# A change to a kernel

A Trainium2 kernel in Tile. Each change is traced through the code before it is run; then its result is given, and at the end why.

## The inputs

From the reference program:

~~~python
kernel_name = 'mk_adj_resnorm_d2_adj_512_8be6e3'
def setup_inputs(seed: int = 0):
    np.random.seed(seed)
    _w = jnp.asarray
    def _rec_inputs():
        import jax
        import jax.numpy as jnp
        _gk = jax.random.key(seed)
        x = -0.001547 + 1.001 * jax.random.normal(jax.random.fold_in(_gk, 1), (128, 128, 512), jnp.float32)
        _w = (1.0 + jnp.arange(128, dtype=jnp.float32)) ** -0.5
        _w = _w / _w.mean()
        _pij = jnp.clip(0.125 * _w[:, None] * _w[None, :], 0.0, 1.0)
        _a = jax.random.uniform(jax.random.fold_in(_gk, 2), (128, 128)) < _pij
        _a = jnp.logical_or(_a, jnp.swapaxes(_a, -1, -2))
        _a = jnp.logical_or(_a, jnp.eye(128, dtype=bool))
        _af = _a.astype(jnp.float32)
        _af = _af * jax.random.uniform(jax.random.fold_in(_gk, 3), (128, 128), jnp.float32, 0.05, 0.237401)
        adj = _af
        return x, adj
    x, adj = _rec_inputs()
    def _L0_gnn_setup():
        import jax, jax.numpy as jnp
        import numpy as np
        key = jax.random.key(seed)
        k1, k2, k3, k4 = jax.random.split(key, 4)
        B, D, N = (4, 128, 512)
        scale = 1.0 / np.sqrt(2 * D)
        x = jax.random.normal(k1, (B, D, N), dtype=jnp.float32)
        W1 = jax.random.normal(k2, (D, D), dtype=jnp.float32) * scale
        W2 = jax.random.normal(k3, (D, D), dtype=jnp.float32) * scale
        b = jax.random.normal(k4, (D,), dtype=jnp.float32) * scale
        return {'x': x, 'W1': W1, 'W2': W2, 'b': b}
    _L0_gnn_all = _L0_gnn_setup()
    _L0_gnn_in = {k: v for k, v in _L0_gnn_all.items() if k in ('b', )}
    del _L0_gnn_all
    def _L1_gnn_setup():
        import jax, jax.numpy as jnp
        import numpy as np
        B, N, D, H = (16, 1025, 512, 8)
        LN_EPS = 1e-05
        def _make_mask(key, n):
            n_proto = n - 1
            adj = jax.random.bernoulli(key, 0.03, (n_proto, n_proto)).astype(jnp.float32)
            adj = jnp.clip(adj + adj.T + jnp.eye(n_proto, dtype=jnp.float32), 0.0, 1.0)
            mask = jnp.zeros((n, n), dtype=jnp.float32)
            mask = mask.at[0, :].set(1.0).at[:, 0].set(1.0)
            mask = mask.at[1:, 1:].set(adj)
            return mask
        key = jax.random.key(seed)
        ks = jax.random.split(key, 7)
        s = 1.0 / np.sqrt(D)
        return {'x': jax.random.normal(ks[0], (B, N, D), dtype=jnp.float32), 'w_qkv': jax.random.uniform(ks[1], (D, 3 * D), dtype=jnp.float32, minval=-s, maxval=s), 'w_proj': jax.random.uniform(ks[2], (D, D), dtype=jnp.float32, minval=-s, maxval=s), 'b_proj': jnp.zeros((D,), dtype=jnp.float32), 'ln_gamma': jnp.ones((D,), dtype=jnp.float32), 'ln_beta': jnp.zeros((D,), dtype=jnp.float32), 'attn_mask': _make_mask(ks[3], N)}
    _L1_gnn_all = _L1_gnn_setup()
    _L1_gnn_in = {k: v for k, v in _L1_gnn_all.items() if k in ('w_qkv', 'w_proj', 'b_proj', 'ln_gamma', 'ln_beta', )}
    del _L1_gnn_all
    return {
        "x": x,
        "adj": adj,
        "L0_gnn_b": _L0_gnn_in["b"],
        "L1_gnn_w_qkv": _L1_gnn_in["w_qkv"],
        "L1_gnn_w_proj": _L1_gnn_in["w_proj"],
        "L1_gnn_b_proj": _L1_gnn_in["b_proj"],
        "L1_gnn_ln_gamma": _L1_gnn_in["ln_gamma"],
        "L1_gnn_ln_beta": _L1_gnn_in["ln_beta"],
    }
~~~

## The kernel

This version passes the check below.

~~~python
from contextlib import ExitStack
import concourse.bass as bass
import concourse.tile as tile
from concourse import mybir
from concourse.bass import ds, ts
from concourse.masks import make_identity
from concourse._compat import with_exitstack
F32 = mybir.dt.float32
AF = mybir.ActivationFunctionType
ALU = mybir.AluOpType
AX = mybir.AxisListType
@with_exitstack
def kernel_body(
    ctx: ExitStack,
    tc: tile.TileContext,
    x: bass.AP,
    adj: bass.AP,
    l0_b: bass.AP,
    w_qkv: bass.AP,
    w_proj: bass.AP,
    b_proj: bass.AP,
    ln_gamma: bass.AP,
    ln_beta: bass.AP,
    out: bass.AP,
):
    nc = tc.nc
    B, P, D = x.shape
    H = 8
    HD = D // H
    KC = D // P
    G = 4
    GT = G * P
    HT = GT // 2
    HE = D // 2
    NG = B // G
    NP = H // 2
    Q = 4
    QS = P // Q
    LA = 10
    EPS = 1e-5
    SCALE = HD ** -0.5
    const = ctx.enter_context(tc.tile_pool(name="const", bufs=1))
    sb = ctx.enter_context(tc.tile_pool(name="sb", bufs=1))
    small = ctx.enter_context(tc.tile_pool(name="small", bufs=4))
    dram = ctx.enter_context(tc.tile_pool(name="dram", bufs=3, space=bass.MemoryType.DRAM))
    psum = ctx.enter_context(tc.tile_pool(name="psum", bufs=1, space=bass.MemoryType.PSUM))
    pin = tc.keep_in_program_order
    def pe(*args, **kwargs):
        pin(nc.tensor.matmul(*args, **kwargs))
    def tt(eng, dst, a, b, op):
        pin(eng.tensor_tensor(dst, a, b, op))
    adj_sb = const.tile([P, P], F32, name="adj_sb")
    nc.sync.dma_start(out=adj_sb, in_=adj)
    bias0 = const.tile([P, 1], F32, name="bias0")
    nc.sync.dma_start(out=bias0, in_=l0_b.unsqueeze(1))
    xs = {}
    def load(f):
        t = sb.tile([P, D], F32, tag="x", name=f"x_{f}", bufs=4)
        pin(nc.sync.dma_start(out=t, in_=x[f]))
        xs[f] = t
    for f in range(3):
        load(f)
    ident = const.tile([P, P], F32, name="ident")
    make_identity(nc, ident)
    mhalf = const.tile([P, 1], F32, name="mhalf")
    nc.gpsimd.memset(mhalf, -0.5)
    adjT = const.tile([P, P], F32, name="adjT")
    pt0 = psum.tile([P, P], F32, tag="pa", name="pt0")
    pin(nc.tensor.transpose(pt0, adj_sb, ident))
    nc.vector.tensor_copy(adjT, pt0)
    mask = const.tile([P, P], F32, name="mask")
    nc.vector.tensor_scalar(mask, adj_sb, 0.0, -3.0e38, ALU.is_equal, ALU.mult)
    def weight(name, src, col1, col2, width):
        w = const.tile([P, 7, 2, width], F32, name=name)
        rows = src.rearrange("(d c p) e -> d p c e", d=2, p=P)
        for i, d, col in ((0, 0, col1), (3, 0, col2), (1, 1, col1), (2, 1, col2)):
            nc.scalar.dma_start(out=w[:, i], in_=rows[d, :, :, ds(col, width)])
        b11, b21, b22, b12 = (w[:, i] for i in range(4))
        nc.gpsimd.tensor_tensor(w[:, 4], b12, b11, ALU.subtract)
        nc.gpsimd.tensor_tensor(w[:, 6], b22, b12, ALU.subtract)
        nc.gpsimd.tensor_tensor(w[:, 5], b22, w[:, 4], ALU.subtract)
        nc.gpsimd.tensor_tensor(w[:, 3], b21, w[:, 5], ALU.subtract)
        return w
    wqk = weight("wqk", w_qkv, 0, D, D)
    wv = weight("wv", w_qkv, 2 * D, 2 * D + HE, HE)
    wp = weight("wp", w_proj, 0, HE, HE)
    bp_bc = const.tile([P, D], F32, name="bp_bc")
    ga_bc = const.tile([P, D], F32, name="ga_bc")
    be_bc = const.tile([P, D], F32, name="be_bc")
    for t, src in ((be_bc, ln_beta), (bp_bc, b_proj), (ga_bc, ln_gamma)):
        nc.scalar.dma_start(out=t, in_=src.partition_broadcast(P))
    class Unit:
        def __init__(self, name, lefts, mm, out):
            self.name, self.lefts, self.mm, self.out = name, lefts, mm, out
            self.banks, self.snaps = {}, {}
        def product(self, i):
            bank, first = {1: (1, True), 6: (1, False), 7: (1, False), 2: (2, True),
                           5: (3, True), 3: (3, False), 4: (4, True)}[i]
            if first:
                self.banks[bank] = psum.tile(
                    [P, 2, HT], F32, tag=f"b{bank}", name=f"b{bank}_{self.name}"
                )
            self.mm(self.banks[bank], i - 1, self.lefts[i], first)
        def snap(self, k):
            t = sb.tile([P, 2, HT], F32, tag=f"u{k}", name=f"u{k}_{self.name}")
            pin(nc.scalar.copy(t, self.banks[1]))
            self.snaps[k] = t
        def result(self, half, col):
            bank, k = {(0, 0): (2, 1), (0, 1): (3, 2), (1, 0): (4, 3), (1, 1): (3, 3)}[half, col]
            pin(
                nc.vector.tensor_tensor(
                    self.out[half, col], self.banks[bank], self.snaps[k], ALU.add
                )
            )
    def left_sums(name, a11, a12, a21, a22):
        s = [
            sb.tile([P, 2, HT], F32, tag=f"{name[0]}s{k}", name=f"s{k}_{name}") for k in range(1, 5)
        ]
        return dict(zip((1, 2, 3, 4, 5, 6, 7), (a11, a12, s[3], a22, s[0], s[1], s[2]))), (
            (s[0], a21, a22, ALU.add),
            (s[1], s[0], a11, ALU.subtract),
            (s[2], a11, a21, ALU.subtract),
            (s[3], a12, s[1], ALU.subtract),
        )
    def run_sums(sums):
        for dst, a, b, op in sums:
            tt(nc.gpsimd, dst, a, b, op)
    def weight_stationary(w, cols):
        def mm(bank, i, left, first):
            for k in range(2):
                for c in range(2):
                    pe(
                        bank[:, k],
                        lhsT=w[:, i, c, ds(cols + k * P, P)],
                        rhs=left[:, c],
                        start=first and k == 0 and c == 0,
                        stop=True,
                        skip_group_check=True,
                    )
        return mm
    def tokens_stationary(w):
        def mm(bank, i, left, first):
            for k in range(2):
                for c in range(2):
                    pe(
                        bank[:, k],
                        lhsT=left[:, c, ts(k, P)],
                        rhs=w[:, i, c],
                        start=first and k == 0 and c == 0,
                        stop=True,
                        skip_group_check=True,
                    )
        return mm
    stat_of = {}
    def bn(src, mv, k):
        st = small.tile([P, 6], F32, tag="st", name=f"st_{k}_{mv.name}")
        pin(nc.vector.bn_stats(st, src))
        pin(nc.vector.bn_aggr(mv[:, k], st))
    def finish_stats(mv, keys):
        if not keys:
            return
        cols = slice(min(k for k, _ in keys), max(k for k, _ in keys) + 1)
        n = cols.stop - cols.start
        rs = small.tile([P, 3], F32, tag="rs", name=f"rs_{mv.name}")
        pin(nc.gpsimd.tensor_scalar(rs[:, cols], mv[:, cols, 1], EPS, None, ALU.add))
        tt(nc.gpsimd, rs[:, cols], rs[:, cols], mhalf.to_broadcast([P, n]), ALU.pow)
        sh = small.tile([P, 3], F32, tag="sh", name=f"sh_{mv.name}")
        pin(
            nc.vector.scalar_tensor_tensor(
                sh[:, cols], mv[:, cols, 0], -1.0, rs[:, cols], ALU.mult, ALU.mult
            )
        )
        for k, key in keys:
            stat_of[key] = rs[:, k : k + 1], sh[:, k : k + 1]
    def normalize(dst, src, key):
        rs, sh = stat_of.pop(key)
        pin(nc.scalar.activation(dst, src, AF.Identity, bias=sh, scale=rs))
    pas, rr, x1s, xts, x1T, spill = {}, {}, {}, {}, {}, {}
    def l0_mm(f):
        pas[f] = psum.tile([P, D], F32, tag="pa", name=f"pa_{f}")
        pe(pas[f], lhsT=adjT, rhs=xs[f], start=True, stop=True)
    def l0_max(f):
        amax = small.tile([P, 1], F32, tag="amax", name=f"amax_{f}")
        pin(nc.vector.tensor_reduce(amax, pas.pop(f), AX.X, ALU.max))
        rr[f] = small.tile([P, 1], F32, tag="r", name=f"r_{f}")
        pin(nc.vector.tensor_scalar(rr[f], amax, bias0, 0.0, ALU.add, ALU.max))
    def l0_add(f):
        pin(nc.scalar.activation(xs[f], xs[f], AF.Identity, bias=rr.pop(f)))
    def l0_norm(f):
        x1s[f] = sb.tile([P, D], F32, tag="x1", name=f"x1_{f}", bufs=2)
        normalize(x1s[f], xs.pop(f), ("y", f))
    def l0_transpose(f):
        g, j = divmod(f, G)
        if j == 0:
            xts[g] = sb.tile([P, Q, KC, G, QS], F32, tag="xt", name=f"xt_{g}")
        pin(
            nc.vector.transpose(
                xts[g][:, :, :, j].rearrange("p q c b -> p c q b"),
                x1s[f].rearrange("p (c q a) -> p c q a", c=KC, q=Q),
            )
        )
    def l0_move(g, part):
        if part == 0:
            x1T[g] = sb.tile([P, KC, G, Q, QS], F32, tag="x1T", name=f"x1T_{g}", bufs=2)
        for i in range(2 * part, 2 * part + 2):
            for q in range(Q):
                pin(
                    nc.sync.dma_start(
                        out=x1T[g][ds(q * QS, QS), :, :, i], in_=xts[g][ds(i * QS, QS), q]
                    )
                )
    def l0_spill(f):
        t = x1s.pop(f)
        tt(nc.gpsimd, t, t, be_bc, ALU.add)
        spill[f] = dram.tile([P, D], F32, tag="spill", name=f"spill_{f}", bufs=24)
        pin(nc.sync.dma_start(out=spill[f], in_=t))
    x_lefts, qk, vs = {}, {}, {}
    def x_sums(g):
        t = x1T.pop(g).rearrange("p c j i b -> p c (j i b)")
        blocks = [t[:, ds(2 * d, 2), ds(h * HT, HT)] for h in range(2) for d in range(2)]
        x_lefts[g], sums = left_sums(f"x_{g}", *blocks)
        run_sums(sums)
    def qk_unit(g, q):
        for h in range(2):
            qk[g, q, h] = sb.tile([P, 2, 2, HT], F32, tag="qk", name=f"qk_{g}_{q}_{h}", bufs=6)
        out = {(h, c): qk[g, q, h][:, c] for h in range(2) for c in range(2)}
        return Unit(f"qk_{g}_{q}", x_lefts[g], weight_stationary(wqk, 2 * q * P), out)
    def v_unit(g):
        for h in range(2):
            vs[g, h] = sb.tile([P, 2, D], F32, tag="v", name=f"v_{g}_{h}", bufs=3)
        out = {(h, c): vs[g, h][:, :, ds(c * HE, HE)] for h in range(2) for c in range(2)}
        return Unit(f"v_{g}", x_lefts.pop(g), tokens_stationary(wv), out)
    pss, prob, psums, pT, pos, oT = {}, {}, {}, {}, {}, {}
    def place(b):
        g, j = divmod(b, G)
        return g, j // 2, j % 2
    def scores(b):
        g, h, jj = place(b)
        pss[b] = [
            psum.tile([P, NP, P], F32, tag=f"pss{par}", name=f"pss{par}_{b}") for par in range(2)
        ]
        for pr in range(NP):
            for par in range(2):
                t = qk[g, pr // 2, h][ds(par * HD, HD), :, pr % 2, ts(jj, P)]
                pe(pss[b][par][:, pr], lhsT=t[:, 0], rhs=t[:, 1], start=True, stop=True)
    def softmax_max(b):
        s = sb.tile([P, 2, NP, P], F32, tag="s", name=f"s_{b}")
        for par in range(2):
            pin(
                nc.vector.scalar_tensor_tensor(
                    s[:, par],
                    pss[b][par],
                    SCALE,
                    mask.unsqueeze(1).to_broadcast([P, NP, P]),
                    ALU.mult,
                    ALU.add,
                )
            )
        del pss[b]
        prob[b] = s.rearrange("p a h m -> p (a h) m")
        nmax = small.tile([P, H], F32, tag="nmax", name=f"nmax_{b}")
        pin(nc.vector.tensor_reduce(nmax, prob[b], AX.X, ALU.max, negate=True))
        return nmax
    def softmax_exp(b, nmax):
        psums[b] = small.tile([P, H], F32, tag="sums", name=f"sums_{b}")
        for i in range(H):
            pin(
                nc.scalar.activation(
                    prob[b][:, i],
                    prob[b][:, i],
                    AF.Exp,
                    bias=nmax[:, i : i + 1],
                    accum_out=psums[b][:, i : i + 1],
                )
            )
    def softmax_div(b):
        rec = small.tile([P, H], F32, tag="rec", name=f"rec_{b}")
        pin(nc.vector.reciprocal(rec, psums.pop(b)))
        p = prob[b]
        tt(nc.vector, p, p, rec.unsqueeze(2).to_broadcast([P, H, P]), ALU.mult)
    def prob_transpose(b):
        u = sb.tile([P, Q, H, QS], F32, tag="pu", name=f"pu_{b}")
        pin(
            nc.vector.transpose(
                u.rearrange("p q h b -> p h q b"),
                prob.pop(b).rearrange("p h (q a) -> p h q a", q=Q),
            )
        )
        return u
    def prob_move(b, u):
        hop = dram.tile([Q, QS, Q, H * QS], F32, tag="hop", name=f"hop_{b}")
        pin(
            nc.sync.dma_start(
                out=hop.rearrange("i a q f -> (i a) (q f)"), in_=u.rearrange("p q h b -> p (q h b)")
            )
        )
        pT[b] = sb.tile([P, Q, H, QS], F32, tag="pT", name=f"pT_{b}")
        for q in range(Q):
            pin(
                nc.sync.dma_start(
                    out=pT[b][ds(q * QS, QS)].rearrange("a i h b -> a i (h b)"),
                    in_=hop[:, :, q].rearrange("i a f -> a i f"),
                )
            )
    def attend(b):
        g, h, jj = place(b)
        v, t = vs[g, h], pT.pop(b)
        pos[b] = psum.tile([P, NP, P], F32, tag="po", name=f"po_{b}")
        for pr in range(NP):
            for par in range(2):
                pe(
                    pos[b][ds(par * HD, HD), pr],
                    lhsT=v[:, jj, ds((2 * pr + par) * HD, HD)],
                    rhs=t[:, :, par * NP + pr],
                    start=True,
                    stop=True,
                )
    def attend_copy(b):
        g, h, jj = place(b)
        if jj == 0:
            oT[g, h] = sb.tile([P, KC, HT], F32, tag="oT", name=f"oT_{g}_{h}", bufs=3)
        pin(nc.scalar.copy(oT[g, h][:, :, ts(jj, P)], pos.pop(b)))
    o_lefts, os_ = {}, {}
    def o_sums(g):
        blocks = [oT[g, h][:, ds(2 * d, 2)] for h in range(2) for d in range(2)]
        o_lefts[g], sums = left_sums(f"o_{g}", *blocks)
        run_sums(sums)
    def o_unit(g):
        for h in range(2):
            os_[g, h] = sb.tile([P, 2, D], F32, tag="o", name=f"o_{g}_{h}", bufs=3)
        out = {(h, c): os_[g, h][:, :, ds(c * HE, HE)] for h in range(2) for c in range(2)}
        return Unit(f"o_{g}", o_lefts.pop(g), tokens_stationary(wp), out)
    zs, xr = {}, {}
    def o_of(b):
        g, h, jj = place(b)
        return os_[g, h][:, jj]
    def tail_bias(b):
        tt(nc.gpsimd, o_of(b), o_of(b), bp_bc, ALU.add)
    def tail_reload(b):
        xr[b] = sb.tile([P, D], F32, tag="xr", name=f"xr_{b}", bufs=2)
        pin(nc.sync.dma_start(out=xr[b], in_=spill.pop(b)))
    def tail_inner(b):
        zs[b] = sb.tile([P, D], F32, tag="z", name=f"z_{b}", bufs=2)
        normalize(zs[b], o_of(b), ("o", b))
    def tail_residual(b):
        tt(nc.gpsimd, zs[b], zs[b], ga_bc, ALU.mult)
        tt(nc.gpsimd, zs[b], zs[b], o_of(b), ALU.add)
        tt(nc.gpsimd, zs[b], zs[b], xr.pop(b), ALU.add)
    def tail_outer(b):
        z = zs.pop(b)
        normalize(z, z, ("z", b))
        pin(nc.sync.dma_start(out=out[b], in_=z))
    units = {}
    for g in range(NG):
        units[G * (g - 1)] = (qk_unit, g, 0)
        units[G * (g - 1) + 1] = (qk_unit, g, 1)
        units[G * (g - 1) + 2] = (v_unit, g)
        units[G * (g + 1) + 3 if g < NG - 1 else B + 2] = (o_unit, g)
    TL = 2 * G + 1
    batch_at = lambda step: [step - TL] if 0 <= step - TL < B else []
    ok = lambda b: 0 <= b < B
    before = None
    for s in range(-LA, B + TL + 2):
        g, j = divmod(s, G)
        f = s + LA
        cur = None
        if s in units:
            make, *which = units[s]
            cur = make(*which)
        ta, tb, tcs = batch_at(s), batch_at(s - 1), batch_at(s - 2)
        mv = small.tile([P, 3, 2], F32, tag="mv", name=f"mv_{s + LA}")
        keys = []
        if ok(s):
            scores(s)
        if ok(f):
            l0_mm(f)
        if before:
            before.snap(3)
            before.result(1, 1)
        for b in tcs:
            tail_outer(b)
        if s > -LA and ok(f + 2):
            load(f + 2)
        for b in ta:
            tail_bias(b)
            tail_reload(b)
        if ok(f - 1):
            l0_norm(f - 1)
        for b in tb:
            tail_inner(b)
        if ok(s):
            nmax = softmax_max(s)
        if before:
            before.result(1, 0)
        for b in tb:
            tail_residual(b)
        if cur:
            cur.product(1)
            cur.snap(1)
            cur.product(2)
        if ok(s):
            softmax_exp(s, nmax)
        if cur:
            cur.result(0, 0)
        if ok(f):
            l0_max(f)
            l0_add(f)
        if ok(f - 1):
            l0_transpose(f - 1)
        if before:
            before.product(3)
            before.result(0, 1)
        if ok(f - 1):
            if (f - 1) % G == G - 1:
                l0_move((f - 1) // G, 0)
            l0_spill(f - 1)
        if ok(s - 1):
            attend(s - 1)
            attend_copy(s - 1)
        if j == 1 and 0 <= g - 1 < NG:
            o_sums(g - 1)
        if j == 3 and 0 <= g + 2 < NG:
            x_sums(g + 2)
        if cur:
            cur.product(6)
            cur.snap(2)
            cur.product(5)
        for b in ta:
            bn(o_of(b), mv, 1)
            keys.append((1, ("o", b)))
        if ok(s):
            softmax_div(s)
            u = prob_transpose(s)
            prob_move(s, u)
        if ok(f - 1) and (f - 1) % G == G - 1:
            l0_move((f - 1) // G, 1)
        if cur:
            cur.product(4)
            cur.product(7)
        for b in tb:
            bn(zs[b], mv, 2)
            keys.append((2, ("z", b)))
        if ok(f):
            bn(xs[f], mv, 0)
            keys.append((0, ("y", f)))
        finish_stats(mv, keys)
        before = cur
_INS = [
    "x",
    "adj",
    "L0_gnn_b",
    "L1_gnn_w_qkv",
    "L1_gnn_w_proj",
    "L1_gnn_b_proj",
    "L1_gnn_ln_gamma",
    "L1_gnn_ln_beta",
]
_OUTS = [((128, 128, 512), "float32")]
def kernel(**inputs):
    import numpy as _np
    import concourse.bacc as _bacc
    import concourse.tile as _tile
    from concourse import mybir as _mybir
    from concourse.bass_utils import run_bass_kernel_spmd as _run
    nc = _bacc.Bacc("TRN2", target_bir_lowering=False, num_devices=1)
    arrays, args = {}, []
    for name in _INS:
        a = _np.ascontiguousarray(inputs[name])
        arrays[f"in_{name}_dram"] = a
        args.append(
            nc.dram_tensor(
                f"in_{name}_dram", a.shape, _mybir.dt.from_np(a.dtype), kind="ExternalInput"
            ).ap()
        )
    for i, (shape, dtype) in enumerate(_OUTS):
        dt = _mybir.dt.from_np(_np.dtype(dtype))
        args.append(nc.dram_tensor(f"out_{i}_dram", shape, dt, kind="ExternalOutput").ap())
    with _tile.TileContext(nc) as tc:
        kernel_body(tc, *args)
    r = _run(nc, [arrays], core_ids=[0])
    got = tuple(r.results[0][f"out_{i}_dram"] for i in range(len(_OUTS)))
    return got[0]
~~~

## The check

Each version is built for the chip and then run in the instruction-level simulator with its race detector on. The run must end, and the outputs must be finite and agree with the reference within bounds. A version can fail by a data race, a semaphore race, a deadlock, NaN or inf, wrong values, a read of memory that it has not written, or a refusal by the build. The simulator fills memory that was never written with NaN and refuses most reads of bytes that still belong to an earlier tile. Tile gives a tile its slot at its first write; tiles of one tag take their slots in the order in which the code first writes them, while other ready work may be reordered; a deadlock over slots is found when the kernel is built.

## Change 1, to the kernel above

~~~diff
--- before.py
+++ after.py
@@ -50,45 +50,59 @@
     def tt(eng, dst, a, b, op):
         pin(eng.tensor_tensor(dst, a, b, op))
     adj_sb = const.tile([P, P], F32, name="adj_sb")
-    nc.sync.dma_start(out=adj_sb, in_=adj)
+    pin(nc.sync.dma_start(out=adj_sb, in_=adj))
     bias0 = const.tile([P, 1], F32, name="bias0")
-    nc.sync.dma_start(out=bias0, in_=l0_b.unsqueeze(1))
+    pin(nc.sync.dma_start(out=bias0, in_=l0_b.unsqueeze(1)))
+    def broadcast(name, src):
+        t = const.tile([P, D], F32, name=name)
+        pin(nc.scalar.dma_start(out=t, in_=src.partition_broadcast(P)))
+        return t
+    be_bc = broadcast("be_bc", ln_beta)
+    bp_bc = broadcast("bp_bc", b_proj)
+    ga_bc = broadcast("ga_bc", ln_gamma)
     xs = {}
+    FIRST = ("x", "x", "x", "x", "z", "z", "xr", "xr")
     def load(f):
-        t = sb.tile([P, D], F32, tag="x", name=f"x_{f}", bufs=4)
+        tag = FIRST[f] if f < len(FIRST) else "x"
+        t = sb.tile([P, D], F32, tag=tag, name=f"x_{f}", bufs=4 if tag == "x" else 2)
         pin(nc.sync.dma_start(out=t, in_=x[f]))
         xs[f] = t
-    for f in range(3):
+    def weight_load(w, src, col1, col2, cols, width):
+        rows = src.rearrange("(d c p) e -> d p c e", d=2, p=P)
+        for i, d, col in ((0, 0, col1), (3, 0, col2), (1, 1, col1), (2, 1, col2)):
+            pin(
+                nc.sync.dma_start(
+                    out=w[:, i, :, ds(cols, width)], in_=rows[d, :, :, ds(col + cols, width)]
+                )
+            )
+    def weight_sums(w, cols, width):
+        t = w[:, :, :, ds(cols, width)]
+        b11, b21, b22, b12 = (t[:, i] for i in range(4))
+        tt(nc.gpsimd, t[:, 4], b12, b11, ALU.subtract)
+        tt(nc.gpsimd, t[:, 6], b22, b12, ALU.subtract)
+        tt(nc.gpsimd, t[:, 5], b22, t[:, 4], ALU.subtract)
+        tt(nc.gpsimd, t[:, 3], b21, t[:, 5], ALU.subtract)
+    WQK = [P, 7, 2, D]
+    wqk = sb.tile(WQK, F32, tag="wqk", name="wqk")
+    wv = const.tile([P, 7, 2, HE], F32, name="wv")
+    wp = const.tile([P, 7, 2, HE], F32, name="wp")
+    for f in range(4):
+        load(f)
+    weight_load(wqk, w_qkv, 0, D, 0, HE)
+    load(4)
+    weight_load(wqk, w_qkv, 0, D, HE, HE)
+    for f in range(5, 8):
         load(f)
     ident = const.tile([P, P], F32, name="ident")
     make_identity(nc, ident)
     mhalf = const.tile([P, 1], F32, name="mhalf")
-    nc.gpsimd.memset(mhalf, -0.5)
+    pin(nc.gpsimd.memset(mhalf, -0.5))
     adjT = const.tile([P, P], F32, name="adjT")
-    pt0 = psum.tile([P, P], F32, tag="pa", name="pt0")
+    pt0 = psum.tile([P, P], F32, tag="po", name="pt0")
     pin(nc.tensor.transpose(pt0, adj_sb, ident))
-    nc.vector.tensor_copy(adjT, pt0)
+    pin(nc.vector.tensor_copy(adjT, pt0))
     mask = const.tile([P, P], F32, name="mask")
-    nc.vector.tensor_scalar(mask, adj_sb, 0.0, -3.0e38, ALU.is_equal, ALU.mult)
-    def weight(name, src, col1, col2, width):
-        w = const.tile([P, 7, 2, width], F32, name=name)
-        rows = src.rearrange("(d c p) e -> d p c e", d=2, p=P)
-        for i, d, col in ((0, 0, col1), (3, 0, col2), (1, 1, col1), (2, 1, col2)):
-            nc.scalar.dma_start(out=w[:, i], in_=rows[d, :, :, ds(col, width)])
-        b11, b21, b22, b12 = (w[:, i] for i in range(4))
-        nc.gpsimd.tensor_tensor(w[:, 4], b12, b11, ALU.subtract)
-        nc.gpsimd.tensor_tensor(w[:, 6], b22, b12, ALU.subtract)
-        nc.gpsimd.tensor_tensor(w[:, 5], b22, w[:, 4], ALU.subtract)
-        nc.gpsimd.tensor_tensor(w[:, 3], b21, w[:, 5], ALU.subtract)
-        return w
-    wqk = weight("wqk", w_qkv, 0, D, D)
-    wv = weight("wv", w_qkv, 2 * D, 2 * D + HE, HE)
-    wp = weight("wp", w_proj, 0, HE, HE)
-    bp_bc = const.tile([P, D], F32, name="bp_bc")
-    ga_bc = const.tile([P, D], F32, name="ga_bc")
-    be_bc = const.tile([P, D], F32, name="be_bc")
-    for t, src in ((be_bc, ln_beta), (bp_bc, b_proj), (ga_bc, ln_gamma)):
-        nc.scalar.dma_start(out=t, in_=src.partition_broadcast(P))
+    pin(nc.vector.tensor_scalar(mask, adj_sb, 0.0, -3.0e38, ALU.is_equal, ALU.mult))
     class Unit:
         def __init__(self, name, lefts, mm, out):
             self.name, self.lefts, self.mm, self.out = name, lefts, mm, out
@@ -122,9 +136,9 @@
             (s[2], a11, a21, ALU.subtract),
             (s[3], a12, s[1], ALU.subtract),
         )
-    def run_sums(sums):
+    def run_sums(sums, eng=None):
         for dst, a, b, op in sums:
-            tt(nc.gpsimd, dst, a, b, op)
+            tt(eng or nc.gpsimd, dst, a, b, op)
     def weight_stationary(w, cols):
         def mm(bank, i, left, first):
             for k in range(2):
@@ -151,33 +165,30 @@
                         skip_group_check=True,
                     )
         return mm
+    NC = 6
     stat_of = {}
     def bn(src, mv, k):
         st = small.tile([P, 6], F32, tag="st", name=f"st_{k}_{mv.name}")
         pin(nc.vector.bn_stats(st, src))
         pin(nc.vector.bn_aggr(mv[:, k], st))
     def finish_stats(mv, keys):
-        if not keys:
+        n = len(keys)
+        if n == 0:
             return
-        cols = slice(min(k for k, _ in keys), max(k for k, _ in keys) + 1)
-        n = cols.stop - cols.start
-        rs = small.tile([P, 3], F32, tag="rs", name=f"rs_{mv.name}")
-        pin(nc.gpsimd.tensor_scalar(rs[:, cols], mv[:, cols, 1], EPS, None, ALU.add))
-        tt(nc.gpsimd, rs[:, cols], rs[:, cols], mhalf.to_broadcast([P, n]), ALU.pow)
-        sh = small.tile([P, 3], F32, tag="sh", name=f"sh_{mv.name}")
-        pin(
-            nc.vector.scalar_tensor_tensor(
-                sh[:, cols], mv[:, cols, 0], -1.0, rs[:, cols], ALU.mult, ALU.mult
-            )
-        )
-        for k, key in keys:
+        sh = small.tile([P, NC], F32, tag="sh", name=f"sh_{mv.name}")
+        pin(nc.vector.tensor_scalar(sh[:, :n], mv[:, :n, 0], -1.0, None, ALU.mult))
+        rs = small.tile([P, NC], F32, tag="rs", name=f"rs_{mv.name}")
+        pin(nc.gpsimd.tensor_scalar(rs[:, :n], mv[:, :n, 1], EPS, None, ALU.add))
+        tt(nc.gpsimd, rs[:, :n], rs[:, :n], mhalf.to_broadcast([P, n]), ALU.pow)
+        tt(nc.gpsimd, sh[:, :n], sh[:, :n], rs[:, :n], ALU.mult)
+        for k, key in enumerate(keys):
             stat_of[key] = rs[:, k : k + 1], sh[:, k : k + 1]
     def normalize(dst, src, key):
         rs, sh = stat_of.pop(key)
         pin(nc.scalar.activation(dst, src, AF.Identity, bias=sh, scale=rs))
     pas, rr, x1s, xts, x1T, spill = {}, {}, {}, {}, {}, {}
-    def l0_mm(f):
-        pas[f] = psum.tile([P, D], F32, tag="pa", name=f"pa_{f}")
+    def l0_mm(f, tag="pa"):
+        pas[f] = psum.tile([P, D], F32, tag=tag, name=f"pa_{f}")
         pe(pas[f], lhsT=adjT, rhs=xs[f], start=True, stop=True)
     def l0_max(f):
         amax = small.tile([P, 1], F32, tag="amax", name=f"amax_{f}")
@@ -187,7 +198,10 @@
     def l0_add(f):
         pin(nc.scalar.activation(xs[f], xs[f], AF.Identity, bias=rr.pop(f)))
     def l0_norm(f):
-        x1s[f] = sb.tile([P, D], F32, tag="x1", name=f"x1_{f}", bufs=2)
+        if f == 2 * G - 1:
+            x1s[f] = sb.tile([P, KC, P], F32, tag="pT", name=f"x1_{f}").rearrange("p c b -> p (c b)")
+        else:
+            x1s[f] = sb.tile([P, D], F32, tag="x1", name=f"x1_{f}", bufs=2)
         normalize(x1s[f], xs.pop(f), ("y", f))
     def l0_transpose(f):
         g, j = divmod(f, G)
@@ -199,6 +213,14 @@
                 x1s[f].rearrange("p (c q a) -> p c q a", c=KC, q=Q),
             )
         )
+    def l0_transpose_pe(f):
+        g, j = divmod(f, G)
+        if j == 0:
+            x1T[g] = sb.tile([P, KC, G, Q, QS], F32, tag="x1T", name=f"x1T_{g}", bufs=2)
+        ps = psum.tile([P, KC, P], F32, tag=f"pss{j % 2}", name=f"pt_{f}")
+        for c in range(KC):
+            pin(nc.tensor.transpose(ps[:, c], x1s[f][:, ts(c, P)], ident))
+        pin(nc.scalar.copy(x1T[g][:, :, j].rearrange("p c i b -> p c (i b)"), ps))
     def l0_move(g, part):
         if part == 0:
             x1T[g] = sb.tile([P, KC, G, Q, QS], F32, tag="x1T", name=f"x1T_{g}", bufs=2)
@@ -219,7 +241,7 @@
         t = x1T.pop(g).rearrange("p c j i b -> p c (j i b)")
         blocks = [t[:, ds(2 * d, 2), ds(h * HT, HT)] for h in range(2) for d in range(2)]
         x_lefts[g], sums = left_sums(f"x_{g}", *blocks)
-        run_sums(sums)
+        return sums
     def qk_unit(g, q):
         for h in range(2):
             qk[g, q, h] = sb.tile([P, 2, 2, HT], F32, tag="qk", name=f"qk_{g}_{q}_{h}", bufs=6)
@@ -330,70 +352,132 @@
             os_[g, h] = sb.tile([P, 2, D], F32, tag="o", name=f"o_{g}_{h}", bufs=3)
         out = {(h, c): os_[g, h][:, :, ds(c * HE, HE)] for h in range(2) for c in range(2)}
         return Unit(f"o_{g}", o_lefts.pop(g), tokens_stationary(wp), out)
+    def last_load():
+        w = sb.tile(WQK, F32, tag="wqk", name="wlast")[:, :2].rearrange("p a b e -> p (a b) e")
+        pin(nc.sync.dma_start(out=w, in_=w_proj.rearrange("(c p) e -> p c e", p=P)))
+        return w
+    def last_project(b, w):
+        g, h, jj = place(b)
+        pp = psum.tile([P, D], F32, tag="pa", name=f"pp_{b}")
+        for c in range(KC):
+            pe(pp, lhsT=oT[g, h][:, c, ts(jj, P)], rhs=w[:, c], start=c == 0, stop=c == KC - 1)
+        if jj == 0:
+            os_[g, h] = sb.tile([P, 2, D], F32, tag="o", name=f"o_{g}_{h}", bufs=3)
+        return pp
     zs, xr = {}, {}
     def o_of(b):
         g, h, jj = place(b)
         return os_[g, h][:, jj]
     def tail_bias(b):
-        tt(nc.gpsimd, o_of(b), o_of(b), bp_bc, ALU.add)
+        if place(b)[0] < NG - 1:
+            tt(nc.gpsimd, o_of(b), o_of(b), bp_bc, ALU.add)
     def tail_reload(b):
-        xr[b] = sb.tile([P, D], F32, tag="xr", name=f"xr_{b}", bufs=2)
+        tag, bufs = ("xr", 2) if b < B - 2 * G else ("x", 4)
+        xr[b] = sb.tile([P, D], F32, tag=tag, name=f"xr_{b}", bufs=bufs)
         pin(nc.sync.dma_start(out=xr[b], in_=spill.pop(b)))
     def tail_inner(b):
-        zs[b] = sb.tile([P, D], F32, tag="z", name=f"z_{b}", bufs=2)
+        tag = "z" if b < B - 2 * G or b % 2 else "x1"
+        zs[b] = sb.tile([P, D], F32, tag=tag, name=f"z_{b}", bufs=2)
         normalize(zs[b], o_of(b), ("o", b))
-    def tail_residual(b):
-        tt(nc.gpsimd, zs[b], zs[b], ga_bc, ALU.mult)
-        tt(nc.gpsimd, zs[b], zs[b], o_of(b), ALU.add)
-        tt(nc.gpsimd, zs[b], zs[b], xr.pop(b), ALU.add)
+    def tail_residual(b, eng):
+        tt(eng, zs[b], zs[b], ga_bc, ALU.mult)
+        tt(eng, zs[b], zs[b], o_of(b), ALU.add)
+        tt(eng, zs[b], zs[b], xr.pop(b), ALU.add)
     def tail_outer(b):
         z = zs.pop(b)
         normalize(z, z, ("z", b))
         pin(nc.sync.dma_start(out=out[b], in_=z))
-    units = {}
-    for g in range(NG):
+    units = {-3: (qk_unit, 0, 0), -2: (qk_unit, 0, 1), -1: (v_unit, 0)}
+    for g in range(1, NG):
         units[G * (g - 1)] = (qk_unit, g, 0)
-        units[G * (g - 1) + 1] = (qk_unit, g, 1)
-        units[G * (g - 1) + 2] = (v_unit, g)
-        units[G * (g + 1) + 3 if g < NG - 1 else B + 2] = (o_unit, g)
-    TL = 2 * G + 1
-    batch_at = lambda step: [step - TL] if 0 <= step - TL < B else []
+        units[G * (g - 1) + 2] = (qk_unit, g, 1)
+        units[G * (g - 1) + 3] = (v_unit, g)
+    for g in range(NG - 1):
+        units[G * (g + 1) + 1] = (o_unit, g)
+    l0_at = {s: [s + LA] for s in range(-1, B - LA)}
+    l0_at.update({-8: [0], -7: [1], -6: [2], -5: [3], -4: [4], -3: [5, 6, 7], -2: [8]})
+    l0_banks = {6: "pss0", 7: "po"}
+    tail_at = {b + 2 * G - 1: [b] for b in range(B - 3 * G + 2)}
+    tail_at.update(
+        {
+            B - 4: [B - 11, B - 10],
+            B - 3: [B - 9],
+            B - 2: [B - 4, B - 6],
+            B - 1: [B - 3, B - 5],
+            B: [B - 2, B - 8],
+            B + 1: [B - 1, B - 7],
+        }
+    )
     ok = lambda b: 0 <= b < B
     before = None
-    for s in range(-LA, B + TL + 2):
+    for s in range(-8, B + 4):
         g, j = divmod(s, G)
-        f = s + LA
+        fs, ns = l0_at.get(s, []), l0_at.get(s - 1, [])
         cur = None
+        if s == -3:
+            xsums = x_sums(0)
         if s in units:
             make, *which = units[s]
             cur = make(*which)
-        ta, tb, tcs = batch_at(s), batch_at(s - 1), batch_at(s - 2)
-        mv = small.tile([P, 3, 2], F32, tag="mv", name=f"mv_{s + LA}")
+        ta, tb, tcs = (tail_at.get(t, []) for t in (s, s - 1, s - 2))
+        mv = small.tile([P, NC, 2], F32, tag="mv", name=f"mv_{s + LA}")
         keys = []
+        late = j == 3
+        def transposes():
+            for n in ns:
+                if n >= G:
+                    l0_transpose(n)
+        def add_beta():
+            for n in ns:
+                l0_spill(n)
+        if s == B - 5:
+            wlast = last_load()
+        if s == -5:
+            weight_load(wv, w_qkv, 2 * D, 2 * D + HE, 0, HE)
+        if s == -4:
+            weight_load(wp, w_proj, 0, HE, 0, HE)
         if ok(s):
             scores(s)
-        if ok(f):
-            l0_mm(f)
+        for f in fs:
+            l0_mm(f, l0_banks.get(f, "pa"))
         if before:
             before.snap(3)
             before.result(1, 1)
         for b in tcs:
             tail_outer(b)
-        if s > -LA and ok(f + 2):
-            load(f + 2)
+        if s == -3:
+            load(8)
+            load(9)
+        elif s > -3 and fs and ok(fs[-1] + 2):
+            load(fs[-1] + 2)
+        for b in ta:
+            tail_reload(b)
+        for n in ns:
+            l0_norm(n)
+            if n < G:
+                l0_transpose_pe(n)
+        for b in tb:
+            tail_inner(b)
+        if s == -7:
+            weight_sums(wqk, 0, HE)
+        if s == -5:
+            weight_sums(wqk, HE, HE)
+        if s == -3:
+            weight_sums(wv, 0, HE)
+        if s == -1:
+            weight_sums(wp, 0, HE)
+        if ok(s):
+            nmax = softmax_max(s)
+        if s == -3:
+            run_sums(xsums, nc.vector)
+        if before:
+            before.result(1, 0)
+        if j == 0 and 0 < g + 1 < NG:
+            run_sums(xsums[2:3])
         for b in ta:
             tail_bias(b)
-            tail_reload(b)
-        if ok(f - 1):
-            l0_norm(f - 1)
         for b in tb:
-            tail_inner(b)
-        if ok(s):
-            nmax = softmax_max(s)
-        if before:
-            before.result(1, 0)
-        for b in tb:
-            tail_residual(b)
+            tail_residual(b, nc.gpsimd if s < B else nc.vector)
         if cur:
             cur.product(1)
             cur.snap(1)
@@ -402,47 +486,61 @@
             softmax_exp(s, nmax)
         if cur:
             cur.result(0, 0)
-        if ok(f):
+        for f in fs:
             l0_max(f)
             l0_add(f)
-        if ok(f - 1):
-            l0_transpose(f - 1)
+        if not late:
+            transposes()
         if before:
             before.product(3)
             before.result(0, 1)
-        if ok(f - 1):
-            if (f - 1) % G == G - 1:
-                l0_move((f - 1) // G, 0)
-            l0_spill(f - 1)
+        if j == 0 and 0 < g + 1 < NG:
+            run_sums(xsums[3:])
+        if j == 2 and 0 < g + 2 < NG:
+            l0_move(g + 2, 0)
+        if not late:
+            add_beta()
         if ok(s - 1):
             attend(s - 1)
             attend_copy(s - 1)
-        if j == 1 and 0 <= g - 1 < NG:
+            if s > B - G:
+                pp = last_project(s - 1, wlast)
+        if j == 0 and 0 <= g - 1 < NG - 1:
             o_sums(g - 1)
-        if j == 3 and 0 <= g + 2 < NG:
-            x_sums(g + 2)
         if cur:
             cur.product(6)
             cur.snap(2)
             cur.product(5)
         for b in ta:
-            bn(o_of(b), mv, 1)
-            keys.append((1, ("o", b)))
+            if b < B - G:
+                bn(o_of(b), mv, len(keys))
+                keys.append(("o", b))
         if ok(s):
             softmax_div(s)
             u = prob_transpose(s)
             prob_move(s, u)
-        if ok(f - 1) and (f - 1) % G == G - 1:
-            l0_move((f - 1) // G, 1)
+        if j == 2 and 0 < g + 2 < NG:
+            l0_move(g + 2, 1)
+        if s > B - G and ok(s - 1):
+            tt(nc.vector, o_of(s - 1), pp, bp_bc, ALU.add)
+            bn(o_of(s - 1), mv, len(keys))
+            keys.append(("o", s - 1))
+        if late:
+            transposes()
         if cur:
             cur.product(4)
             cur.product(7)
         for b in tb:
-            bn(zs[b], mv, 2)
-            keys.append((2, ("z", b)))
-        if ok(f):
-            bn(xs[f], mv, 0)
-            keys.append((0, ("y", f)))
+            bn(zs[b], mv, len(keys))
+            keys.append(("z", b))
+        for f in fs:
+            bn(xs[f], mv, len(keys))
+            keys.append(("y", f))
+        if j == 3 and 0 < g + 2 < NG:
+            xsums = x_sums(g + 2)
+            run_sums(xsums[:2])
+        if late:
+            add_beta()
         finish_stats(mv, keys)
         before = cur
 _INS = [
~~~

### Trace

1. Hunks in order.
   - Constant loads: now pinned. `be_bc`, `bp_bc` and `ga_bc` load first on the scalar queue.
   - `load`: frames 4 to 7 take tags `z`, `z`, `xr`, `xr`.
   - Weights: split into `weight_load` and `weight_sums`. `wqk` moves to pool `sb`, tag `wqk`.
   - `pt0`: moves to PSUM tag `po`.
   - `run_sums` takes an engine. `finish_stats` uses packed columns (NC = 6).
   - `l0_mm` takes a tag. `x1_7` goes in tag `pT`. `l0_transpose_pe` is new (PSUM `pss0`/`pss1`).
   - `x_sums`: returns its sums, which are run in parts.
   - `last_load` (tag `wqk`) and `last_project` (PSUM `pa`, SBUF `o`) are new.
   - Tail: tags `x` and `x1` are used near the end. Schedules `units`, `l0_at`, `tail_at` and the loop body are reordered.

2. Startup, x slots. Frames 0-3 fill the four `x` slots, 4-5 fill `z`, 6-7 fill `xr`. `load(8)` and `load(9)` at s=-3 need x_0 and x_1 released. `l0_norm(0)` at s=-7 and `l0_norm(1)` at s=-6 are their last readers. Frames 4-7 are normalized at s=-3 and s=-2, while the first `tail_inner` comes at s=8. Closed.

3. Startup PSUM. `l0_transpose_pe` for n=0..3 writes `pss0`, `pss1`, `pss0`, `pss1` at s=-7..-4, each read by a scalar copy. At s=-3, `l0_mm(6, "pss0")` and `l0_mm(7, "po")` come after those, and `scores(0)` is at s=0. Tags `pa`, `po`, `pss0`, `pss1` and `b1`..`b4` make eight 2 KiB banks. Each transpose outputs fp32 from fp32 input and does not accumulate. Closed.

4. Do weights exist before use? `weight_sums(wqk, 0, HE)` at s=-7 and the other half at s=-5 precede `qk_unit(0, 0)` at s=-3. `wv` is summed at s=-3 for the unit at s=-1. `wp` is summed at s=-1, used at s=5. The formulas write indices 4, 6, 5, then overwrite 3 after reading b12. Closed.

5. x sums across groups. At s=-1, `run_sums(xsums[:2])` overwrites tags s1 and s2 after products 6 and 5 of `v_unit(0)`. At s=0, `xsums[2:3]` follows product 7 of the previous step, and `xsums[3:]` follows `before.product(3)`, the last reader of s4. `qk_unit(1, 0)` uses s3 in product 7 and s4 in product 3 at s=1. Each is written before its read. Closed.

6. `xt` and `x1T`. Frame n = s+9 in steady state. At j=2, n%4=3 and the not-late `transposes()` precedes `l0_move(g + 2, 0)`. At j=3, the late `transposes()` starts the next `xt` after `l0_move(.., 1)` of the previous step. The last, s=118, moves group 31. Closed.

7. `wlast`. `last_load` at s=123 reuses the `wqk` slot. `qk_unit(31, 1)` runs at s=122, and its product 3 is at s=123, later in the text than the DMA. Is that a cycle? The DMA waits on the sync queue for PE work. PE reaches `before.product(3)` through `scores(123)` and products 1 and 2 of `v_unit(31)`, whose inputs were produced by DMAs issued before s=123. No per-engine loop appears.

8. Tag `o`, three slots, steady state. `o_unit(g)` runs at s=4g+5. `os_[g,0]` is first written by `result(0, 0)` in that step and `os_[g,1]` by `result(1, 1)` at s=4g+6. Tail of b: ta at b+7, last reads at b+8 (`tail_inner`, `tail_residual`). `os_[0,0]` is last read at s=9, `os_[0,1]` at s=11. `os_[1,0]` is first written at s=9 (third slot) and `os_[1,1]` at s=10 reuses `os_[0,0]`. Closed for the middle.

9. Tag `o` at the end. `o_unit(29)` runs at s=121 and writes `os_[29,0]` at 121 and `os_[29,1]` at 122. `os_[28,1]` (b=114, 115) is last read at s=123.
   `tail_at[124]` = [117, 118], `tail_at[125]` = [119], `tail_at[126]` = [124, 122]. So `os_[29,0]` (116, 117) is last read at s=125 and `os_[29,1]` (118, 119) at s=126.
   At s=125, `o_unit(30)`'s `result(0, 0)` first writes `os_[30,0]`, taking the `os_[28,1]` slot. Later in the same step `tt(nc.vector, o_of(s - 1), pp, bp_bc, ALU.add)` with b=124 first writes `os_[31,0]`, taking the `os_[29,0]` slot.
   At s=126, `before.result(1, 1)` first writes `os_[30,1]`. The slots now hold `os_[30,0]`, `os_[31,0]` and `os_[29,1]`; only the last can be freed, by `tail_residual(119)` in this same step.

10. Can the vector engine simply wait there? `tail_residual(119, ...)` runs on GpSimd since 126 < B. Ahead of it in the pinned GpSimd order stands `for b in ta: tail_bias(b)`. For 124, `place(b)[0] < NG - 1` is false and it is skipped. For 122, place gives (30, 1, 0), so `tt(nc.gpsimd, o_of(b), o_of(b), bp_bc, ALU.add)` reads and writes `os_[30,1][:, 0]`.
    That add needs `result(1, 1)` and `result(1, 0)`, the vector writes of `os_[30,1]`.
    Cycle: `result(1, 1)` waits for the slot of `os_[29,1]`; the slot waits for `tail_residual(119)`; that stands behind `tail_bias(122)` on GpSimd; `tail_bias(122)` waits for `result(1, 1)`.

11. Ways out tested. Could `os_[30,1]` get a slot before `os_[31,0]`? Tiles of one tag are first written in code order, and b=124's add precedes `result(1, 1)` both in the tag and on the pinned vector queue. Could GpSimd swap the two? `tt` pins both. Could b=119 finish sooner? Its stats are made at s=125, but its residual adds are written only under `tb` at s=126. No way out; the cycle is independent of timing.

12. Remaining end places. `spill`: b=120 is spilled by s=112 and reloaded at s=128, with fewer than 24 tiles live. `mv` has at most 4 columns used (two ta or projected, two tb, fs empty late), within 6; at s=-3 three frames use three. `last_project` operands are fp32 SBUF into one `pa` bank, with `start` on c=0 only. GpSimd operands in the tail are all SBUF. These close.

13. Forecast: the startup and steady state hold, but at s=126 the three `o` slots and the pinned GpSimd order form a certain cycle, with `os_[31,0]` having taken the slot that `os_[30,1]` would need. Tile should find it while building, as a deadlock over slots, before any value is computed.

Verdict before the run: it deadlocks (chance of passing: 4 in 100).

### Result

The version deadlocked.

~~~text
DeadlockException: Deadlock detected!
Tile o_30_1_17676 (needed by I-17811, InstTensorTensor from kernel.py::125) is waiting for a slot of tag 'o' of pool 'sb' (bufs=3); all of that tag's slots are held by o_29_1_17241, o_30_0_17675, o_31_0_17746.
If the tiles on a line above must be live at the same time, raise bufs= for their tag or give some of them another tag.
  line 576, in kernel: with _tile.TileContext(nc) as tc:
~~~

## Trying a fix

Steps 9 and 10 found this: `o_30_1` waits while `o_29_1`, `o_30_0` and `o_31_0` hold all three slots of tag `o`. The group 31 outputs can instead use tag `x1T`, whose two slots are idle once `v_unit(31)` has read its inputs.

~~~diff
--- before.py
+++ after.py
@@ -363,5 +363,5 @@
             pe(pp, lhsT=oT[g, h][:, c, ts(jj, P)], rhs=w[:, c], start=c == 0, stop=c == KC - 1)
         if jj == 0:
-            os_[g, h] = sb.tile([P, 2, D], F32, tag="o", name=f"o_{g}_{h}", bufs=3)
+            os_[g, h] = sb.tile([P, 2, D], F32, tag="x1T", name=f"o_{g}_{h}", bufs=2)
         return pp
     zs, xr = {}, {}
~~~

At s=126 `o_30_1` can take the slot of `o_29_0`, last read at s=125. `o_31_0` and `o_31_1` follow `x1T_30` and `x1T_31`, whose readers end by s=123. They need 4 KiB in slots of 8 KiB, so the space total stays. The later `x`, `z` and `x1` reuses close when recounted. A wrong value or race that the build failure hid remains possible, but is less likely than a pass. Chance of passing: 88 in 100.

The patched version passed the check.

The run confirms that the patch closes the slot cycle and that the whole version passes; it was not run on a chip. The patch cures the fault. It gives up no part of the change, and ties group 31's outputs to the already finished readers of two `x1T` tiles. Writing `tail_residual` ahead of `tail_bias` would break only the cycle at s=126. At s=127 the add for b=126 first writes `os_[31,1]` while `os_[30,0]`, `os_[31,0]` and `os_[30,1]` hold the three `o` slots. None of them is freed before the vector engine's `tail_residual` calls at s=128, and these are pinned behind that add. The patch removes this shortage too, because both tiles of group 31 leave the tag. The reordering was not run.

## Why change 1 failed

The rule is stated under the check: a tile takes a slot of its tag at its first write, and first writes of one tag keep the order of the code. If every slot of the tag is held by a tile whose last reader is pinned behind the waiting first write, or behind an instruction that needs that write, none of them is ever freed.

In the kernel before the change, `os_[31, h]` came only from `o_unit` at `B + 2`, with tails in batch order.

On a chip. The build stops while the instructions are being ordered, so no program exists and nothing reaches a chip.

The trace in hindsight. Steps 9 to 11 decided it, and they hold: step 9 gives the slot holders, step 10 the GpSimd half of the cycle, and step 11 the missing way out under the tags as written. The patched version settles that the startup tag sharing in steps 2 and 3 and the `wqk` reuse in step 7 build and run in the simulator. No second fault showed. Steps 9 to 11 stop at the first cycle and do not list `os_[31,1]`, the fourth `o` tile that would be live at s=127.

To carry over. When a change reorders a schedule or adds a new first writer to a shared tag, list the slot holders at each first write that it affects. For each holder that must be freed, check whether its last reader must wait, through a pinned engine order or through data, for the first write that is waiting for the slot.
